# A change to a kernel

A Trainium2 kernel in raw Bass. Each change is traced through the code before it is run; then its result is given, and at the end why.

## The reference

~~~python
import numpy as np
import jax
import jax.numpy as jnp
def _softmax(x, axis=-1):
    return jax.nn.softmax(x, axis=axis)
def _gelu(x):
    return jax.nn.gelu(x, approximate=True)
def _silu(x):
    return jax.nn.silu(x)
def _sigmoid(x):
    return jax.nn.sigmoid(x)
def _layernorm(x, axis=-1, eps=1e-05):
    m = jnp.mean(x, axis=axis, keepdims=True)
    v = jnp.var(x, axis=axis, keepdims=True)
    return (x - m) / jnp.sqrt(v + eps)
def _scatter_add(tgt, idx, src, axis=0):
    return tgt.at[idx].add(src)
def _segment_sum(src, seg, n):
    return jax.ops.segment_sum(src, seg, n)
kernel_name = 'mk_metaformer_d1_conv_nchw128_r4_4e395d'
def setup_inputs(seed: int=0):
    np.random.seed(seed)
    _w = jnp.asarray
    def _rec_inputs():
        import jax
        import jax.numpy as jnp
        _gk = jax.random.key(seed)
        x = -7.109e-05 + 0.9999 * jax.random.normal(jax.random.fold_in(_gk, 1), (8, 32, 64, 64), jnp.float32)
        return x
    x = _rec_inputs()
    def _L0_conv_setup():
        import jax, jax.numpy as jnp
        import numpy as np
        HEADS = 4
        WS = 8
        EPS = 1e-06
        key = jax.random.key(seed)
        k1, k2, k3 = jax.random.split(key, 3)
        B, C, H, W = (8, 32, 64, 64)
        x = jax.random.normal(k1, (B, C, H, W), dtype=jnp.float32)
        norm_w = jnp.ones((C,), dtype=jnp.float32)
        norm_b = jnp.zeros((C,), dtype=jnp.float32)
        qkv_w = jax.random.normal(k2, (3 * C, C), dtype=jnp.float32) * C ** (-0.5)
        qkv_b = jnp.zeros((3 * C,), dtype=jnp.float32)
        proj_w = jax.random.normal(k3, (C, C), dtype=jnp.float32) * C ** (-0.5)
        proj_b = jnp.zeros((C,), dtype=jnp.float32)
        return {'x': x, 'norm_w': norm_w, 'norm_b': norm_b, 'qkv_w': qkv_w, 'qkv_b': qkv_b, 'proj_w': proj_w, 'proj_b': proj_b}
    _L0_conv_all = _L0_conv_setup()
    _L0_conv_in = {k: v for k, v in _L0_conv_all.items() if k in ('norm_w', 'norm_b', 'qkv_w', 'qkv_b', 'proj_w', 'proj_b')}
    del _L0_conv_all
    def _L0_ffn_setup():
        import jax, jax.numpy as jnp
        import numpy as np
        B, N, D, C, E, K = (8, 2048, 32, 32, 8, 2)
        key = jax.random.key(seed)
        k0, k1, k2 = jax.random.split(key, 3)
        x = jax.random.normal(k0, (B, N, D), dtype=jnp.float32)
        router_w = jax.random.normal(k1, (D, E), dtype=jnp.float32) * 0.05
        router_b = jnp.zeros((E,), dtype=jnp.float32)
        expert_w = jax.random.normal(k2, (E, D, C), dtype=jnp.float32) * (1.0 / np.sqrt(D))
        expert_b = jnp.zeros((E, C), dtype=jnp.float32)
        return {'x': x, 'router_w': router_w, 'router_b': router_b, 'expert_w': expert_w, 'expert_b': expert_b}
    _L0_ffn_all = _L0_ffn_setup()
    _L0_ffn_in = {k: v for k, v in _L0_ffn_all.items() if k in ('router_w', 'router_b', 'expert_w', 'expert_b')}
    del _L0_ffn_all
    return {'x': x, 'L0_conv_norm_w': _L0_conv_in['norm_w'], 'L0_conv_norm_b': _L0_conv_in['norm_b'], 'L0_conv_qkv_w': _L0_conv_in['qkv_w'], 'L0_conv_qkv_b': _L0_conv_in['qkv_b'], 'L0_conv_proj_w': _L0_conv_in['proj_w'], 'L0_conv_proj_b': _L0_conv_in['proj_b'], 'L0_ffn_router_w': _L0_ffn_in['router_w'], 'L0_ffn_router_b': _L0_ffn_in['router_b'], 'L0_ffn_expert_w': _L0_ffn_in['expert_w'], 'L0_ffn_expert_b': _L0_ffn_in['expert_b']}
def reference(x, L0_conv_norm_w, L0_conv_norm_b, L0_conv_qkv_w, L0_conv_qkv_b, L0_conv_proj_w, L0_conv_proj_b, L0_ffn_router_w, L0_ffn_router_b, L0_ffn_expert_w, L0_ffn_expert_b):
    import jax
    import jax.numpy as jnp
    def _L0_conv_ref(x, norm_w, norm_b, qkv_w, qkv_b, proj_w, proj_b):
        import jax, jax.numpy as jnp
        import numpy as np
        HEADS = 4
        WS = 8
        EPS = 1e-06
        B, C, H, W = x.shape
        heads, ws = (HEADS, WS)
        d = C // heads
        Nh, Nw = (H // ws, W // ws)
        scale = d ** (-0.5)
        mean = x.mean(axis=(2, 3), keepdims=True)
        var = x.var(axis=(2, 3), keepdims=True)
        xn = (x - mean) / jnp.sqrt(var + EPS)
        xn = norm_w[None, :, None, None] * xn + norm_b[None, :, None, None]
        qkv = jnp.einsum('oc,bchw->bohw', qkv_w, xn) + qkv_b[None, :, None, None]
        q, k, v = jnp.split(qkv, 3, axis=1)
        def window(t):
            t = t.reshape(B, heads, d, Nh, ws, Nw, ws)
            t = t.transpose(0, 3, 5, 1, 4, 6, 2)
            return t.reshape(B, Nh, Nw, heads, ws * ws, d)
        qw, kw, vw = (window(q), window(k), window(v))
        attn = jax.nn.softmax(jnp.einsum('...qd,...kd->...qk', qw, kw) * scale, axis=-1)
        out = jnp.einsum('...qk,...kd->...qd', attn, vw)
        out = out.reshape(B, Nh, Nw, heads, ws, ws, d)
        out = out.transpose(0, 3, 6, 1, 4, 2, 5).reshape(B, C, H, W)
        out = jnp.einsum('oc,bchw->bohw', proj_w, out) + proj_b[None, :, None, None]
        return out
    def _L0_ffn_ref(x, router_w, router_b, expert_w, expert_b):
        import jax, jax.numpy as jnp
        import numpy as np
        B, N, D, C, E, K = (8, 2048, 32, 32, 8, 2)
        router_probs = jax.nn.softmax(x @ router_w + router_b, axis=-1)
        top_p, top_i = jax.lax.top_k(router_probs, K)
        top_p = top_p / jnp.sum(top_p, axis=-1, keepdims=True)
        expert_out = jnp.einsum('bnd,edc->bnec', x, expert_w) + expert_b
        gathered = jnp.take_along_axis(expert_out, top_i[..., None], axis=2)
        return jnp.einsum('bnk,bnkc->bnc', top_p, gathered)
    def _gn(v, G=32, eps=1e-05):
        B_, C_, H_, W_ = v.shape
        g = v.reshape(B_, G, C_ // G, H_, W_)
        m = jnp.mean(g, axis=(2, 3, 4), keepdims=True)
        s = jnp.var(g, axis=(2, 3, 4), keepdims=True)
        return ((g - m) / jnp.sqrt(s + eps)).reshape(v.shape)
    def _ln_c(v, eps=1e-06):
        m = jnp.mean(v, axis=1, keepdims=True)
        s = jnp.var(v, axis=1, keepdims=True)
        return (v - m) / jnp.sqrt(s + eps)
    def _ln_t(v, eps=1e-05):
        m = jnp.mean(v, axis=-1, keepdims=True)
        s = jnp.var(v, axis=-1, keepdims=True)
        return (v - m) / jnp.sqrt(s + eps)
    def _to_tokens(v):
        B_, C_, H_, W_ = v.shape
        return v.reshape(B_, C_, H_ * W_).transpose(0, 2, 1)
    def _from_tokens(t, like):
        B_, C_, H_, W_ = like.shape
        return t.transpose(0, 2, 1).reshape(B_, C_, H_, W_)
    x = x + _L0_conv_ref(_ln_c(x), L0_conv_norm_w, L0_conv_norm_b, L0_conv_qkv_w, L0_conv_qkv_b, L0_conv_proj_w, L0_conv_proj_b)
    t = _to_tokens(x)
    t = t + _L0_ffn_ref(_ln_t(t), L0_ffn_router_w, L0_ffn_router_b, L0_ffn_expert_w, L0_ffn_expert_b)
    x = _from_tokens(t, x)
    return x
_drawn_inputs = setup_inputs
def setup_inputs(seed=0):
    import zlib
    import numpy as np
    out = dict(_drawn_inputs(seed))
    spreads = {'L0_conv_norm_w': (1.0, 0.2),
     'L0_conv_norm_b': (0.0, 0.1),
     'L0_conv_qkv_b': (0.0, 0.1),
     'L0_conv_proj_b': (0.0, 0.1),
     'L0_ffn_router_b': (0.0, 0.1),
     'L0_ffn_expert_b': (0.0, 0.1)}
    factors = {}
    for name, (base, spread) in spreads.items():
        noise = np.random.default_rng([zlib.crc32(name.encode()), seed]).standard_normal(out[name].shape)
        drawn = base * np.exp(spread * noise) if base else spread * noise
        out[name] = jnp.asarray(drawn.astype(out[name].dtype))
    for name, factor in factors.items():
        out[name] = (out[name] * factor).astype(out[name].dtype)
    return out
~~~

## The kernel

This version passes the check below. Parts that the changes do not touch are left out, as marked.

~~~python
from contextlib import ExitStack
import concourse.bass as bass
from concourse import mybir
B, C, H, W = 8, 32, 64, 64
HEADS, WS, E = 4, 8, 8
D = C // HEADS
TOK = WS * WS
NW = W // WS
P = 128
IMG = P // C
GROUPS = B // IMG
CHUNK = WS * W
BANDS = H // WS
CHUNKS = GROUPS * BANDS
QUAD = 4
QUADS = CHUNKS // QUAD
PAIRS = IMG // 2
HALVES = HEADS // 2
SPLITS = 3
SCALE = float(D) ** -0.5
EPS_CONV, EPS_FFN, EPS_INST = 1e-6, 1e-5, 1e-6
# ... lines 22 to 26 left out
FAR = -3.0e38
# ... lines 28 to 31 left out
AX = mybir.AxisListType
def metaformer_block(nc, io):
    x_v = io["x"].rearrange("(g b) c y x -> g (b c) (y x)", b=IMG)
    out_v = io["out"].rearrange("(g b) c (n y) x -> (b c) g n (y x)", b=IMG, y=WS)
    with ExitStack() as ctx:
        def sb(name, shape, dt=F32):
            return ctx.enter_context(nc.sbuf_tensor(name, shape, dt))
        def sem(name):
            return ctx.enter_context(nc.semaphore(name))
        stage = sb("stage", [P, CHUNKS * CHUNK])
        x_win = sb("x_win", [P, CHUNKS * CHUNK])
        act_all = sb("act_all", [P, CHUNKS * CHUNK])
        half = 2 * IMG * CHUNK
        q_img = stage[:, 0:half].rearrange("p (u win b t) -> p u win b t", u=2, win=NW, b=IMG)
        k_head = stage[:, half:2 * half].rearrange("p (u h n) -> p u h n", u=2, h=HEADS)
        x_rep = stage[:, :].rearrange("p (v b j n) -> p v b j n", v=2, b=IMG, j=2)
        t_norm = x_win
# ... lines 49 to 57 left out
        rstd = sb("rstd", [P, CHUNK])
        stats = sb("stats", [P, CHUNKS, 6])
        moments = sb("moments", [P, GROUPS, 2])
        inst = sb("inst", [P, 4, GROUPS])
        inst_s = sb("inst_s", [P, CHUNKS])
        inst_t = sb("inst_t", [P, CHUNKS])
        x_cur = sb("x_cur", [P, CHUNK])
        q_sb = sb("q_sb", [P, CHUNK])
# ... lines 66 to 73 left out
        gate_rows = sb("gate_rows", [P, QUADS * QUAD * CHUNK], BF16)
# ... lines 75 to 78 left out
        const, at = {}, 0
# ... lines 80 to 87 left out
        gate_in = gate_f32[:, 0:2 * IMG * P]
        gate_sel = sb("gate_sel_sb", [P, 2 * IMG * P], BF16)
        qb_scaled = sb("qb_scaled", [P, 1])
        proj_bias = sb("proj_bias", [P, 1])
        bank = [ctx.enter_context(nc.psum_tensor(f"bank{i}", [P, 512], F32)) for i in range(8)]
        x_loaded = [sem(f"x_loaded{q}") for q in range(QUADS)]
        first_loaded = sem("first_loaded")
        weights_loaded = sem("weights_loaded")
        gate_in_loaded = sem("gate_in_loaded")
        filled = sem("filled")
        x_win_ready = sem("x_win_ready")
# ... lines 99 to 101 left out
        ln1, ln2 = norm_sems("ln1"), norm_sems("ln2")
        stats_done = sem("stats_done")
        inst_step = sem("inst_step")
        inst_std = sem("inst_std")
        affine_ready = sem("affine_ready")
        bias_ps = sem("bias_ps")
        biases_ready = sem("biases_ready")
# ... lines 109 to 112 left out
        q_done = sem("q_done")
        k_done = sem("k_done")
        v_done = sem("v_done")
        q_masks = sem("q_masks")
# ... lines 117 to 140 left out
        XC, NORMED, X2, SH, EXP, OT, SC, Y, SUM, OUT, ONE = 2, 2, 3, 2, 2, 2, 2, 4, 2, 2, 1
# ... lines 142 to 144 left out
        def _(sp):
            per = BANDS // QUAD
            for q in range(QUADS):
                sp.dma_start(stage[:, q * QUAD * CHUNK:(q + 1) * QUAD * CHUNK],
                             x_v[q // per, :, (q % per) * QUAD * CHUNK:(q % per + 1) * QUAD * CHUNK]
                             ).then_inc(x_loaded[q], 16)
            def move_gates(ats):
                for j, at in enumerate(ats):
                    for s in range(SPLITS):
                        sp.dma_start(gate_rows[32 * s:32 * s + 32, bass.ds(at, CHUNK)],
                                     gate_parts[32 * j:32 * j + 32, s, :]).then_inc(gates_in[j], 16)
            def repeat_tokens(at, pair):
                for b in range(IMG):
                    for e in range(IMG):
                        sp.dma_start(x_rep[32 * e:32 * e + 32, pair, b, :, :].rearrange("p j n -> p (j n)"),
                                     t_norm[32 * b:32 * b + 32, bass.ds(at, 2 * CHUNK)]).then_inc(x_rep_in[pair], 16)
            first = [j * CHUNK for j in range(QUAD)]
# ... lines 162 to 167 stand in the diff
                used0 = sp.snap(q * QUAD + (2 + SUM))
                split, used1 = sp.snap(q * GATE_OPS + (2 * GATE_OPS + ONE)), sp.snap(q * QUAD + (4 + SUM))
                ats = [sp.snap(q * (QUAD * CHUNK) + (QUAD + j) * CHUNK) for j in range(QUAD)]
                sp.wait_ge(summed, used0)
                repeat_tokens(ats[0], 0)
                sp.wait_ge(gate_step, split)
                move_gates(ats)
                sp.wait_ge(summed, used1)
                repeat_tokens(ats[2], 1)
        @block.gpsimd
# ... lines 178 to 189 stand in the diff
                    pool.tensor_copy(
# ... lines 191 to 196 stand in the diff
                        c = i * (2 * QUAD) + (u * QUAD + j)
                        pool.wait_ge(summed, c + 1 + SUM)
                        pool.dma_start(out_v[:, bass.ds(i, 1), u * QUAD + j, :].rearrange("p a n -> p (a n)"),
# ... lines 200 to 210 stand in the diff
            for j in range(QUAD):
# ... lines 212 to 224 stand in the diff
            nc.scalar.activation(target[:, bass.ds(c * CHUNK, CHUNK)], bank[j % 2][:, :], ACT.Copy)
            if j == 0:
                act.wait_ge(sems["var_ps"], quad + ONE)
            nc.scalar.activation(squares[:, j, :], bank[j % 2][:, :], ACT.Square).then_inc(sems["squared"], 1)
        def deviations(act, sems, quad, eps, at=2):
            act.wait_ge(sems["var_ps"], quad + (1 + ONE))
            act.wait_ge(sems["rstd_ready"], quad + ONE)
            nc.scalar.activation(std[:, :], bank[at][:, :], ACT.Sqrt, bias=eps).then_inc(sems["std_ready"], 1)
        def reciprocals(dve, sems, quad):
            dve.wait_ge(sems["std_ready"], quad + (1 + ONE))
            dve.wait_ge(sems["rstd_ps"], quad * QUAD + ONE)
            nc.vector.reciprocal(rstd[:, :], std[:, :]).then_inc(sems["rstd_ready"], 1)
        def normalise(dve, sems, quad, j, target, banks):
            c = quad * QUAD + j
            at = bass.ds(c * CHUNK, CHUNK)
            dve.wait_ge(sems["rstd_ps"], c + (1 + ONE))
            nc.vector.tensor_tensor(target[:, at], target[:, at], bank[banks[j % len(banks)]][:, :],
                                    ALU.mult).then_inc(sems["normed"], 1)
        LN1_BANKS, LN2_BANKS, LN2_FIRST = (3, 4), (3, 0, 1), (3, 1, 2)
        @block.tensor
        def _(pe):
            for s, k in ((proj_ps, ONE), (ln1["var_ps"], ONE), (ln2["var_ps"], ONE),
# ... lines 247 to 271 stand in the diff
                nc.tensor.matmul(bank[0][:, :], const["c_wq"][:, :], x_cur[:, :],
                                 start=True, stop=True).then_inc(q_ps, 1)
            def keys(m):
# ... lines 275 to 282 stand in the diff
                                                x_cur[:, w * TOK:w * TOK + TOK], const["c_wv"][:, hl, :],
                                                start=True, stop=True)
                last.then_inc(v_ps, 1)
            def score(m, u, w):
                if w == 0:
                    pe.wait_ge(q_masks, m + 1)
                    pe.wait_ge(k_masks, m + 1)
                pe.wait_ge(shifted_done, m * NW + (w + 1))
                for p in range(PAIRS):
                    last = nc.tensor.matmul(bank[2 + w % 2][:, p * 256:p * 256 + 256],
                                            q_img[:, u, w, 2 * p:2 * p + 2, :].rearrange("p b t -> p (b t)"),
                                            k_head[:, u, :, w * TOK:w * TOK + TOK], start=True, stop=True)
                last.then_inc(score_ps, 1)
            def turn(n, w):
                pe.wait_ge(shifted_done, n * NW + (w + 1 + SH))
                pe.wait_ge(exp_done, n * NW + (w + 1))
                for k in range(PAIRS * HALVES):
                    last = nc.tensor.transpose(bank[4 + w % 2][:, k * P:k * P + P],
                                               shifted[:, w % 4, k * P:k * P + P], const["c_ident"][:, :])
                last.then_inc(turned_ps, 1)
            def weigh(n, u, w):
                if w == 0:
                    pe.wait_ge(v_done, n * 2 + 2)
                if w % 4 == 0:
                    pe.wait_ge(o_turned, n * 2 + (w // 4 + 1))
                pe.wait_ge(exp_done, n * NW + (w + 1 + EXP))
                for b in range(IMG):
                    for hh in range(HALVES):
                        at, k = hh * 256 + (w % 4) * TOK, (b // 2) * HALVES + hh
                        last = nc.tensor.matmul(
                            bank[6 + w // 4][32 * b:32 * b + 32, at:at + TOK],
                            v_cols[:, u, (w * IMG + b) * HALVES + hh, :, :, :].rearrange("p b n d -> p (b n d)"),
                            probs[:, w % 4, k * P + (b % 2) * TOK:k * P + (b % 2) * TOK + TOK],
                            start=True, stop=True)
                last.then_inc(pv_ps, 1)
            def project(n, k_waits):
                pe.wait_ge(o_back, n * 2 + 2)
# ... lines 320 to 327 stand in the diff
                    if not final:
                        if w == 1:
                            queries(m + 1)
                        if w == 2:
                            keys(m + 1)
                    if w >= 2:
                        turn(m, w - 2)
                    elif not first:
                        turn(m - 1, w - 2 + NW)
                    if w >= 3:
                        weigh(m, u, w - 3)
                    elif not first:
                        weigh(m - 1, 1 - u, w - 3 + NW)
                    if w == 4 and not final:
                        values(m + 1)
                    if final and w == 1:
                        pe.wait_ge(x2_done, CHUNKS - 2 + X2)
                    if final and w == 2:
                        pe.wait_ge(v_done, CHUNKS * 2)
                    if final and 1 <= w < 1 + QUAD:
                        centre(pe, ln2, 0, w - 1, tokens)
                    if final and w == 5:
# ... lines 350 to 359 stand in the diff
                chunk(i * 2 + 2, 0)
            chunk(CHUNKS - 1, 1, final=True)
            turn(CHUNKS - 1, NW - 2)
            weigh(CHUNKS - 1, 1, NW - 3)
            turn(CHUNKS - 1, NW - 1)
            weigh(CHUNKS - 1, 1, NW - 2)
            for j in range(3):
# ... lines 367 to 380 stand in the diff
                pe.wait_ge(scaled_done, (quad * QUAD + j) * 8 + (k + 1))
                nc.tensor.matmul(bank[4 + k % 2][:, :], gate_sel[:, k * P:(k + 1) * P], gate_rows[:, bass.ds(at, CHUNK)],
                                 start=True, stop=True).then_inc(gate_ps, 1)
            def expert(quad, j, k):
                eh, b = k // IMG, k % IMG
                pe.wait_ge(scaled_done, (quad * QUAD + j) * 8 + (k + 1 + SC))
                nc.tensor.matmul(bank[6 + j % 2][32 * b:32 * b + 32, :], const["c_we"][:, eh, :],
# ... lines 388 to 402 stand in the diff
                    pe.wait_ge(summed, quad * QUAD + (j + 1))
                    nc.tensor.matmul(bank[6 + j % 2][:, :], const["c_eb"][:, j, :],
                                     gate_f32[:, bass.ds(quad * CHUNK, CHUNK)],
                                     start=True, stop=False, skip_group_check=True)
                    for k in range(2 * IMG):
# ... lines 408 to 410 left out
                        if norm_next:
# ... lines 412 to 415 left out
            pe.wait_ge(x2_done, CHUNKS - 1 + X2)
            project(CHUNKS - 1, CHUNKS)
            pe.wait_ge(x2_done, CHUNKS + X2)
# ... lines 419 to 426 left out
            with pe.Fori(0, QUADS - 2) as q:
                mixture(q, norm_next=True)
            mixture(QUADS - 2)
            mixture(QUADS - 1)
        @block.scalar
        def _(act):
            for sems in (ln1, ln2):
                act.sem_inc(sems["squared"], XC)
                act.sem_inc(sems["std_ready"], ONE)
            act.sem_inc(exp_done, EXP)
            act.dma_start(weights[:, 0:first_cols], io["weights"][:, 0:first_cols]).then_inc(first_loaded, 16)
# ... lines 438 to 453 stand in the diff
                                     ).then_inc(x_cur_ready, 1)
            def copy_queries(m):
                act.wait_ge(q_ps, m + 1)
                act.wait_ge(q_masks, m)
                nc.scalar.activation(q_sb[:, :], bank[0][:, :], ACT.Identity, bias=qb_scaled[:, 0:1],
                                     scale=SCALE).then_inc(q_done, 1)
            def copy_keys(m):
                act.wait_ge(k_ps, m + 1)
# ... lines 462 to 467 stand in the diff
                one = nc.scalar.activation(k_head[:, u, h, :], k_sb[:, :], ACT.Copy,
                                           scale=const["c_masks"][:, IMG + h:IMG + h + 1])
                if h == HEADS - 1:
                    one.then_inc(k_masks, 1)
            def copy_values(m, u):
                act.wait_ge(v_ps, m + 1)
                for hl in range(2):
                    nc.scalar.activation(v_cols[64 * hl:64 * hl + 64, u, :, hl, 0, :],
                                         bank[1][64 * hl:64 * hl + 64, :].rearrange("p (g d) -> p g d", d=D),
                                         ACT.Copy).then_inc(v_done, 1)
            def exps(n, w):
                act.wait_ge(turned_ps, n * NW + (w + 1))
                nc.scalar.activation(probs[:, w % 4, :], bank[4 + w % 2][:, :], ACT.Exp).then_inc(exp_done, 1)
            def chunk(m, u, first=False, final=False):
                for w in range(NW):
                    if w >= 2:
                        exps(m, w - 2)
                    elif not first:
                        exps(m - 1, w - 2 + NW)
                    if not final:
                        if w == 0:
                            current(m + 1)
                        if w == 1:
# ... lines 491 to 513 stand in the diff
                chunk(i * 2 + 2, 0)
            chunk(CHUNKS - 1, 1, final=True)
            exps(CHUNKS - 1, NW - 2)
            exps(CHUNKS - 1, NW - 1)
            def layer_norm(quad):
                for j in range(QUAD):
                    square(act, ln2, quad, j, t_norm)
                deviations(act, ln2, quad, const["c_eps"][:, 1:2])
# ... lines 522 to 529 stand in the diff
            gate_exps(QUADS - 1)
        @block.vector
        def _(dve):
            for s, k in ((ln1["normed"], NORMED), (ln2["normed"], NORMED), (x2_done, X2), (o_turned, OT),
# ... lines 534 to 585 stand in the diff
                nc.vector.tensor_reduce(neg_max[:, w % 4, :], t, AX.X, ALU.max, negate=True).then_inc(max_done, 1)
                dve.wait_ge(max_done, m * NW + (w + 1))
                nc.vector.tensor_tensor(shifted[:, w % 4, :].rearrange("p (g k) -> p g k", k=TOK), t,
                                        neg_max[:, w % 4, :].unsqueeze(2).to_broadcast([P, PAIRS * HEADS, TOK]),
                                        ALU.add).then_inc(shifted_done, 1)
            def outputs(n, hf):
                dve.wait_ge(pv_ps, n * NW + (4 * hf + 4))
                t = o_tok[:, hf, :, :]
                nc.vector.transpose(t.rearrange("p g c -> p (g c)"), bank[6 + hf][:, :]).then_inc(o_turned, 1)
# ... lines 595 to 598 left out
                for p in range(PAIRS):
                    last = nc.vector.tensor_tensor(
# ... lines 601 to 604 left out
                last.then_inc(o_normed, 1)
# ... lines 606 to 609 left out
            def residual(n):
                dve.wait_ge(proj_ps, n + 1 + ONE)
                at = bass.ds(n * CHUNK, CHUNK)
                nc.vector.scalar_tensor_tensor(out=act_all[:, at], in0=bank[0][:, :], scalar=proj_bias[:, 0:1],
                                               in1=x_win[:, at], op0=ALU.add, op1=ALU.add).then_inc(x2_done, 1)
# ... lines 615 to 631 stand in the diff
                chunk(i * 2 + 2, 0)
            chunk(CHUNKS - 1, 1, final=True)
            reciprocals(dve, ln2, 0)
            residual(CHUNKS - 2)
            for j in range(QUAD):
                normalise(dve, ln2, 0, j, t_norm, LN2_FIRST)
            outputs(CHUNKS - 1, 0)
            outputs(CHUNKS - 1, 1)
            residual(CHUNKS - 1)
# ... lines 641 to 647 left out
            def gates(quad, n, first=False):
# ... lines 649 to 652 left out
                if n == 0:
                    one = v.tensor_scalar(logit, bank[2][:, :], const["c_rb"][:, 0:1], None, ALU.add)
                elif n == 1:
                    one = v.transpose(logit_t, logit)
                elif n == 2:
                    one = v.tensor_reduce(small[:, best, :], g(logit_t), AX.X, ALU.max)
                elif n == 3:
                    one = v.tensor_tensor(g(g_a), g(logit_t), wide(best), ALU.is_equal)
                elif n == 4:
                    one = v.tensor_tensor(g(g_b), g(g_a), rank8, ALU.mult)
                elif n == 5:
                    one = v.tensor_reduce(small[:, best_rank, :], g(g_b), AX.X, ALU.max)
                elif n == 6:
                    one = v.tensor_tensor(g(g_mask1), g(g_b), wide(best_rank), ALU.is_equal)
                elif n == 7:
                    one = v.scalar_tensor_tensor(out=g_rest, in0=g_mask1, scalar=FAR, in1=logit_t,
# ... lines 669 to 681 left out
                elif n == 14:
                    dve.wait_ge(gate_exp, quad + 1)
                    one = v.tensor_scalar(small[:, total, :], small[:, e_gap, :], 1.0, None, ALU.add)
                elif n == 15:
                    one = v.reciprocal(small[:, p_best, :], small[:, total, :])
                elif n == 16:
                    one = v.tensor_tensor(small[:, p_second, :], small[:, e_gap, :], small[:, p_best, :], ALU.mult)
                elif n == 17:
                    one = v.tensor_tensor(g(g_a), g(g_mask1), wide(p_best), ALU.mult)
                elif n == 18:
                    one = v.tensor_tensor(g(g_b), g(g_mask2), wide(p_second), ALU.mult)
                elif n == 19:
                    one = v.tensor_tensor(gate_t, g_a, g_b, ALU.add)
                elif n == 20:
                    one = v.transpose(g_rest, gate_t)
                elif n == 21:
                    one = v.tensor_copy(gate_f32[:, bass.ds(quad * CHUNK, CHUNK)], g_rest)
                elif n == 22:
# ... lines 700 to 702 left out
                    one = v.tensor_copy(gate_parts[:, 0, :], g_rest)
                elif n == 23:
                    one = v.tensor_tensor(g_a, g_rest, gate_parts[:, 0, :], ALU.subtract)
                elif n == 24:
                    one = v.tensor_copy(gate_parts[:, 1, :], g_a)
                else:
                    one = v.tensor_tensor(gate_parts[:, 2, :], g_a, gate_parts[:, 1, :], ALU.subtract)
                one.then_inc(gate_step, 1)
            def mixture(quad, gate_next=False, norm_next=False):
                for j in range(QUAD):
# ... lines 713 to 715 left out
                    for k in range(2 * IMG):
                        n = j * 2 * IMG + k
                        dve.wait_ge(gate_ps, c * 8 + (k + 1))
                        dve.wait_ge(y_step, c * 8 + (k + 1))
                        nc.vector.tensor_tensor(scaled[:, k % 4, :], x_rep[:, j // 2, k % IMG, j % 2, :],
# ... lines 721 to 730 stand in the diff
                        out_sb[:, j % 2, :].rearrange("p (y win x) -> p win y x", win=NW, y=WS),
# ... lines 732 to 744 stand in the diff
            mixture(QUADS - 1)
def _layout(i):
    import numpy as np
# ... lines 748 to 766 left out
    spread = np.zeros((QUAD, IMG, E, QUAD, IMG, C), f)
    router = np.zeros((IMG, C, QUAD, QUAD, IMG, E), f)
# ... lines 769 to 785 left out
        "c_eps": np.tile(np.array([EPS_CONV, EPS_FFN, EPS_INST], f), (P, 1)),
# ... lines 787 to 792 left out
        "c_router": router.reshape(P, QUAD, P), "c_rb": np.tile(w["ffn_router_b"], P // E).reshape(P, 1),
# ... lines 794 to 812 left out
~~~

## The check

Each version is built for the chip and then run in the instruction-level simulator with its race detector on. The run must end, and the outputs must be finite and agree with the reference within bounds. A version can fail by a data race, a semaphore race, a deadlock, NaN or inf, wrong values, a read of memory that it has not written, or a refusal by the build. The simulator fills memory that was never written with NaN and refuses most reads of bytes that still belong to an earlier tile.

## Change 1, to the kernel above

~~~diff
--- before.py
+++ after.py
@@ -162,6 +162,7 @@
             sp.wait_ge(ln2["normed"], QUAD + NORMED)
             repeat_tokens(first[0], 0)
             repeat_tokens(first[2], 1)
+            sp.wait_ge(filled, 4)
             sp.wait_ge(gate_step, GATE_OPS + ONE)
             move_gates(first)
             with sp.Fori(0, QUADS - 1) as q:
@@ -178,12 +179,11 @@
         def _(pool):
             pool.sem_inc(out_free, OUT)
             pool.memset(v_flat, 0.0).then_inc(filled, 1)
-            pool.memset(gate_rows[:, :], 0.0).then_inc(filled, 1)
-            pool.wait_ge(filled, 2)
+            pool.wait_ge(filled, 1)
             for b in range(2):
                 pool.memset(v_cols[b * 64:b * 64 + 64, :, :, b, 1, :].rearrange("p u g d -> p (u g) d"),
                             1.0).then_inc(filled, 1)
-                pool.wait_ge(filled, 3 + b)
+                pool.wait_ge(filled, 2 + b)
             for q in range(QUADS):
                 pool.wait_ge(x_loaded[q], 16)
                 with pool.Fori(q * QUAD, (q + 1) * QUAD) as c:
@@ -191,6 +191,7 @@
                         x_win[:, bass.ds(c * CHUNK, CHUNK)].rearrange("p (win y x) -> p win y x", win=NW, y=WS),
                         stage[:, bass.ds(c * CHUNK, CHUNK)].rearrange("p (y win x) -> p win y x", win=NW, y=WS),
                     ).then_inc(x_win_ready, 1)
+            pool.memset(gate_rows[:, :], 0.0).then_inc(filled, 1)
             with pool.Fori(0, QUADS // 2) as i:
                 for u in range(2):
                     for j in range(QUAD):
@@ -200,11 +201,16 @@
                                        out_sb[:, j % 2, :]).then_inc(stored, 16)
                         pool.wait_ge(stored, c * 16 + 16)
                         pool.sem_inc(out_free, 1)
-        def centre(pe, sems, quad, j, source):
+        def cols(half):
+            return slice(0, CHUNK) if half is None else slice(half * CHUNK // 2, (half + 1) * CHUNK // 2)
+        def centre(pe, sems, quad, j, source, half=None):
             c = quad * QUAD + j
-            pe.wait_ge(sems["squared"], c + 1)
-            nc.tensor.matmul(bank[j % 2][:, :], const["c_centre"][:, :], source(c),
-                             start=True, stop=True).then_inc(sems["centred_ps"], 1)
+            if half != 1:
+                pe.wait_ge(sems["squared"], c + 1)
+            one = nc.tensor.matmul(bank[j % 2][:, cols(half)], const["c_centre"][:, :], source(c, half),
+                                   start=True, stop=True)
+            if half != 0:
+                one.then_inc(sems["centred_ps"], 1)
         def variances(pe, sems, quad, at=2):
             pe.wait_ge(sems["std_ready"], quad + ONE)
             pe.wait_ge(sems["squared"], quad * QUAD + (QUAD + XC))
@@ -212,13 +218,16 @@
                 last = nc.tensor.matmul(bank[at][32 * j:32 * j + 32, :], const["c_mean"][:, :], squares[:, j, :],
                                         start=True, stop=True)
             last.then_inc(sems["var_ps"], 1)
-        def spread(pe, sems, quad, j, banks):
+        def spread(pe, sems, quad, j, banks, half=None):
             c = quad * QUAD + j
             if j == 0:
                 pe.wait_ge(sems["rstd_ready"], quad + (1 + ONE))
-            pe.wait_ge(sems["normed"], c + (1 + NORMED - len(banks)))
-            nc.tensor.matmul(bank[banks[j % len(banks)]][:, :], const["c_spread"][:, j, :], rstd[:, :],
-                             start=True, stop=True).then_inc(sems["rstd_ps"], 1)
+            if half != 1:
+                pe.wait_ge(sems["normed"], c + (1 + NORMED - len(banks)))
+            one = nc.tensor.matmul(bank[banks[j % len(banks)]][:, cols(half)], const["c_spread"][:, j, :],
+                                   rstd[:, cols(half)], start=True, stop=True)
+            if half != 0:
+                one.then_inc(sems["rstd_ps"], 1)
         def square(act, sems, quad, j, target):
             c = quad * QUAD + j
             act.wait_ge(sems["centred_ps"], c + 1)
@@ -247,25 +256,24 @@
                          (ln1["rstd_ps"], ONE), (ln2["rstd_ps"], ONE)):
                 pe.sem_inc(s, k)
             pe.sem_inc(y_step, Y)
-            def natural(c):
+            def natural(c, half):
                 return stage[:, bass.ds(c * CHUNK, CHUNK)].rearrange("p (y win x) -> p win y x", win=NW, y=WS)
             pe.wait_ge(first_loaded, 16)
-            pe.wait_ge(x_loaded[0], 16)
-            for j in range(QUAD):
-                centre(pe, ln1, 0, j, natural)
+            for q in range(2):
+                pe.wait_ge(x_loaded[q], 16)
+                for j in range(QUAD):
+                    centre(pe, ln1, q, j, natural)
+                variances(pe, ln1, q)
+            for q in range(2, QUADS):
+                pe.wait_ge(x_loaded[q], 16)
+            with pe.Fori(0, QUADS - 2) as q:
+                for j in range(QUAD):
+                    spread(pe, ln1, q, j, LN1_BANKS)
+                    centre(pe, ln1, q + 2, j, natural)
+                variances(pe, ln1, q + 2)
             pe.wait_ge(weights_loaded, 16)
             nc.tensor.matmul(bank[7][:, 0:1], const["c_wp"][:, :], const["c_vb"][:, :],
                              start=True, stop=True).then_inc(bias_ps, 1)
-            variances(pe, ln1, 0)
-            for q in range(1, QUADS):
-                pe.wait_ge(x_loaded[q], 16)
-            with pe.Fori(0, QUADS - 1) as q:
-                for j in range(QUAD):
-                    spread(pe, ln1, q, j, LN1_BANKS)
-                    centre(pe, ln1, q + 1, j, natural)
-                variances(pe, ln1, q + 1)
-            for j in range(QUAD):
-                spread(pe, ln1, QUADS - 1, j, LN1_BANKS)
             def queries(m):
                 pe.wait_ge(x_cur_ready, m + 1)
                 pe.wait_ge(x2_done, m + 1)
@@ -275,8 +283,9 @@
                 pe.wait_ge(q_done, m + 1)
                 nc.tensor.matmul(bank[0][:, :], const["c_wk"][:, :], x_cur[:, :],
                                  start=True, stop=True).then_inc(k_ps, 1)
-            def values(m):
-                pe.wait_ge(v_done, m * 2)
+            def values(m, first=False):
+                if not first:
+                    pe.wait_ge(v_done, m * 2)
                 for w in range(NW):
                     for hl in range(2):
                         last = nc.tensor.matmul(bank[1][64 * hl:64 * hl + 64, w * 64:w * 64 + 64],
@@ -320,8 +329,9 @@
                 pe.wait_ge(k_done, k_waits)
                 nc.tensor.matmul(bank[0][:, :], const["c_wp"][:, :], o_chan[:, :],
                                  start=True, stop=True).then_inc(proj_ps, 1)
-            def tokens(c):
-                return act_all[:, bass.ds(c * CHUNK, CHUNK)]
+            def tokens(c, half):
+                at = cols(half)
+                return act_all[:, bass.ds(c * CHUNK + at.start, at.stop - at.start)]
             def chunk(m, u, first=False, final=False):
                 for w in range(NW):
                     score(m, u, w)
@@ -350,10 +360,14 @@
                         variances(pe, ln2, 0, at=1)
                     if w == 6 and not first:
                         project(m - 1, CHUNKS if final else m + 2)
+            for j in range(QUAD):
+                spread(pe, ln1, QUADS - 2, j, LN1_BANKS)
+            queries(0)
+            for j in range(QUAD):
+                spread(pe, ln1, QUADS - 1, j, LN1_BANKS)
+            keys(0)
+            values(0, first=True)
             pe.wait_ge(biases_ready, 1)
-            queries(0)
-            keys(0)
-            values(0)
             chunk(0, 0, first=True)
             with pe.Fori(0, CHUNKS // 2 - 1) as i:
                 chunk(i * 2 + 1, 1)
@@ -367,14 +381,15 @@
                 spread(pe, ln2, 0, j, LN2_FIRST)
             weigh(CHUNKS - 1, 1, NW - 1)
             spread(pe, ln2, 0, 3, LN2_FIRST)
-            def router(quad, j):
-                if j == 0:
+            def router(quad, j, half=None):
+                if j == 0 and half != 1:
                     pe.wait_ge(ln2["normed"], quad * QUAD + (QUAD + NORMED))
                     pe.wait_ge(ln2["std_ready"], quad + (1 + ONE))
-                one = nc.tensor.matmul(bank[2][:, :], const["c_router"][:, j, :],
-                                       t_norm[:, bass.ds((quad * QUAD + j) * CHUNK, CHUNK)],
+                at = cols(half)
+                one = nc.tensor.matmul(bank[2][:, at], const["c_router"][:, j, :],
+                                       t_norm[:, bass.ds((quad * QUAD + j) * CHUNK + at.start, at.stop - at.start)],
                                        start=(j == 0), stop=(j == QUAD - 1), skip_group_check=True)
-                if j == QUAD - 1:
+                if j == QUAD - 1 and half != 0:
                     one.then_inc(logits_ps, 1)
             def spread_gates(quad, j, k):
                 at = (quad * QUAD + j) * CHUNK
@@ -388,15 +403,15 @@
                                  scaled[:, k % 4, :], start=False, stop=(eh == 1),
                                  skip_group_check=True).then_inc(y_step, 1)
             def next_norm(quad, at):
-                if at in (1, 3, 5, 7):
-                    centre(pe, ln2, quad, at // 2, tokens)
+                if at < 2 * QUAD:
+                    centre(pe, ln2, quad, at // 2, tokens, half=at % 2)
                 if at == 9:
                     pe.wait_ge(gate_step, (quad - 1) * GATE_OPS + (1 + ONE))
                     variances(pe, ln2, quad)
-                if at in (15, 17, 19, 21):
-                    spread(pe, ln2, quad, (at - 15) // 2, LN2_BANKS)
-                if at in (24, 26, 28, 30):
-                    router(quad, (at - 24) // 2)
+                if 0 <= at - 13 < 2 * QUAD:
+                    spread(pe, ln2, quad, (at - 13) // 2, LN2_BANKS, half=(at - 13) % 2)
+                if 0 <= at - 23 < 2 * QUAD:
+                    router(quad, (at - 23) // 2, half=(at - 23) % 2)
             def mixture(quad, norm_next=False):
                 for j in range(QUAD):
                     pe.wait_ge(gates_in[j], quad * (SPLITS * 16) + SPLITS * 16)
@@ -438,16 +453,18 @@
             act.dma_start(weights[:, first_cols:], io["weights"][:, first_cols:]).then_inc(weights_loaded, 16)
             act.dma_start(gate_in, io["gate_sel"]).then_inc(gate_in_loaded, 16)
             act.wait_ge(first_loaded, 16)
-            for j in range(QUAD):
-                square(act, ln1, 0, j, act_all)
-            deviations(act, ln1, 0, const["c_eps"][:, 0:1])
-            with act.Fori(0, QUADS - 1) as q:
+            def first_norm(quad):
                 for j in range(QUAD):
-                    square(act, ln1, q + 1, j, act_all)
-                deviations(act, ln1, q + 1, const["c_eps"][:, 0:1])
-            act.wait_ge(inst_step, 2)
-            nc.scalar.activation(inst[:, 0, :], moments[:, :, 1], ACT.Sqrt, bias=const["c_eps"][:, 2:3]
-                                 ).then_inc(inst_std, 1)
+                    square(act, ln1, quad, j, act_all)
+                deviations(act, ln1, quad, const["c_eps"][:, 0:1])
+            first_norm(0)
+            first_norm(1)
+            with act.Fori(0, QUADS - 2) as q:
+                first_norm(q + 2)
+            def instance_deviation(g):
+                act.wait_ge(inst_step, g * 4 + 1)
+                nc.scalar.activation(inst[:, 0, g:g + 1], moments[:, g, 1:2], ACT.Sqrt, bias=const["c_eps"][:, 2:3]
+                                     ).then_inc(inst_std, 1)
             def current(m):
                 nc.scalar.activation(x_cur[:, :], act_all[:, bass.ds(m * CHUNK, CHUNK)], ACT.Identity,
                                      bias=inst_t[:, bass.ds(m, 1)], scale=inst_s[:, bass.ds(m, 1)]
@@ -462,6 +479,13 @@
                 act.wait_ge(k_masks, m)
                 nc.scalar.activation(k_sb[:, :], bank[0][:, :], ACT.Identity,
                                      bias=const["c_kb"][:, 0:1]).then_inc(k_done, 1)
+            def mask_queries(m, u, b):
+                if b == 0:
+                    act.wait_ge(q_done, m + 1)
+                one = nc.scalar.activation(q_img[:, u, :, b, :], q_sb[:, :].rearrange("p (win t) -> p win t", win=NW),
+                                           ACT.Copy, scale=const["c_masks"][:, b:b + 1])
+                if b == IMG - 1:
+                    one.then_inc(q_masks, 1)
             def mask_keys(m, u, h):
                 if h == 0:
                     act.wait_ge(k_done, m + 1)
@@ -491,23 +515,30 @@
                             copy_queries(m + 1)
                         if w == 2:
                             copy_keys(m + 1)
-                        if 3 <= w < 3 + HEADS:
-                            mask_keys(m + 1, 1 - u, w - 3)
-                        if w == 5:
+                        for k in range(2):
+                            if w in (3, 4):
+                                mask_queries(m + 1, 1 - u, 2 * (w - 3) + k)
+                            if w in (5, 6):
+                                mask_keys(m + 1, 1 - u, 2 * (w - 5) + k)
+                        if w == 7:
                             copy_values(m + 1, 1 - u)
                     if final and 1 <= w < 1 + QUAD:
                         square(act, ln2, 0, w - 1, t_norm)
                     if final and w == 6:
                         deviations(act, ln2, 0, const["c_eps"][:, 1:2], at=1)
+            instance_deviation(0)
             act.wait_ge(affine_ready, 1)
             current(0)
             copy_queries(0)
+            act.wait_ge(x_win_ready, CHUNKS)
+            for b in range(IMG):
+                mask_queries(0, 0, b)
             copy_keys(0)
-            act.wait_ge(x_win_ready, CHUNKS)
             for h in range(HEADS):
                 mask_keys(0, 0, h)
-            act.wait_ge(filled, 4)
+            act.wait_ge(filled, 3)
             copy_values(0, 0)
+            instance_deviation(1)
             chunk(0, 0, first=True)
             with act.Fori(0, CHUNKS // 2 - 1) as i:
                 chunk(i * 2 + 1, 1)
@@ -522,8 +553,8 @@
             def gate_exps(quad):
                 act.wait_ge(gate_step, quad * GATE_OPS + (10 + ONE))
                 nc.scalar.activation(small[:, 5, :], small[:, 4, :], ACT.Exp).then_inc(gate_exp, 1)
+            layer_norm(1)
             gate_exps(0)
-            layer_norm(1)
             with act.Fori(0, QUADS - 2) as q:
                 layer_norm(q + 2)
                 gate_exps(q + 1)
@@ -534,52 +565,51 @@
                          (shifted_done, SH), (scaled_done, SC), (summed, SUM), (gate_step, ONE),
                          (ln1["rstd_ready"], ONE), (ln2["rstd_ready"], ONE)):
                 dve.sem_inc(s, k)
-            dve.wait_ge(weights_loaded, 16)
-            dve.wait_ge(gate_in_loaded, 16)
-            nc.vector.tensor_scalar(qb_scaled[:, :], const["c_qb"][:, :], SCALE, None, ALU.mult)
-            nc.vector.tensor_copy(gate_sel[:, :], gate_in)
-            dve.wait_ge(bias_ps, 1)
-            nc.vector.tensor_tensor(proj_bias[:, :], bank[7][:, 0:1], const["c_pb"][:, :],
-                                    ALU.add).then_inc(biases_ready, 1)
             def statistics(quad):
                 for j in range(QUAD):
                     c = quad * QUAD + j
                     dve.wait_ge(ln1["normed"], c + (1 + NORMED))
                     nc.vector.bn_stats(stats[:, bass.ds(c, 1), :].rearrange("p a s -> p (a s)"),
                                        act_all[:, bass.ds(c * CHUNK, CHUNK)]).then_inc(stats_done, 1)
-            reciprocals(dve, ln1, 0)
-            with dve.Fori(0, QUADS - 1) as q:
-                for j in range(QUAD):
-                    normalise(dve, ln1, q, j, act_all, LN1_BANKS)
-                statistics(q)
-                reciprocals(dve, ln1, q + 1)
-            for j in range(QUAD):
-                normalise(dve, ln1, QUADS - 1, j, act_all, LN1_BANKS)
-            statistics(QUADS - 1)
-            dve.wait_ge(stats_done, CHUNKS)
-            for g in range(GROUPS):
+            def instance_norm(g):
+                dve.wait_ge(stats_done, (g + 1) * BANDS)
                 nc.vector.bn_aggr(moments[:, g, :], stats[:, g * BANDS:(g + 1) * BANDS, :]
                                   .rearrange("p n s -> p (n s)")).then_inc(inst_step, 1)
-            dve.wait_ge(inst_std, 1)
-            nc.vector.reciprocal(inst[:, 1, :], inst[:, 0, :]).then_inc(inst_step, 1)
-            dve.wait_ge(inst_step, 3)
-            nc.vector.tensor_scalar(inst[:, 2, :], inst[:, 1, :], const["c_nw"][:, 0:1], None,
-                                    ALU.mult).then_inc(inst_step, 1)
-            dve.wait_ge(inst_step, 4)
-            nc.vector.tensor_tensor(inst[:, 3, :], moments[:, :, 0], inst[:, 2, :], ALU.mult).then_inc(inst_step, 1)
-            dve.wait_ge(inst_step, 5)
-            for g in range(GROUPS):
+                dve.wait_ge(inst_std, g + 1)
+                nc.vector.reciprocal(inst[:, 1, g:g + 1], inst[:, 0, g:g + 1]).then_inc(inst_step, 1)
+                dve.wait_ge(inst_step, g * 4 + 2)
+                nc.vector.tensor_scalar(inst[:, 2, g:g + 1], inst[:, 1, g:g + 1], const["c_nw"][:, 0:1], None,
+                                        ALU.mult).then_inc(inst_step, 1)
+                dve.wait_ge(inst_step, g * 4 + 3)
+                nc.vector.tensor_tensor(inst[:, 3, g:g + 1], moments[:, g, 0:1], inst[:, 2, g:g + 1],
+                                        ALU.mult).then_inc(inst_step, 1)
+                dve.wait_ge(inst_step, g * 4 + 4)
                 at = slice(g * BANDS, (g + 1) * BANDS)
                 nc.vector.tensor_copy(inst_s[:, at], inst[:, 2, g:g + 1].to_broadcast([P, BANDS]))
-                last = nc.vector.tensor_scalar(inst_t[:, at], inst[:, 3, g:g + 1].to_broadcast([P, BANDS]),
-                                               -1.0, const["c_nb"][:, 0:1], ALU.mult, ALU.add)
-            last.then_inc(affine_ready, 1)
-            def mask_queries(m, u, b):
-                dve.wait_ge(q_done, m + 1)
-                one = nc.vector.tensor_scalar(q_img[:, u, :, b, :], q_sb[:, :].rearrange("p (win t) -> p win t", win=NW),
-                                              const["c_masks"][:, b:b + 1], None, ALU.mult)
-                if b == IMG - 1:
-                    one.then_inc(q_masks, 1)
+                nc.vector.tensor_scalar(inst_t[:, at], inst[:, 3, g:g + 1].to_broadcast([P, BANDS]),
+                                        -1.0, const["c_nb"][:, 0:1], ALU.mult, ALU.add).then_inc(affine_ready, 1)
+            def first_norm(quad):
+                for j in range(QUAD):
+                    normalise(dve, ln1, quad, j, act_all, LN1_BANKS)
+            reciprocals(dve, ln1, 0)
+            with dve.Fori(0, QUADS - 2) as q:
+                first_norm(q)
+                reciprocals(dve, ln1, q + 1)
+                statistics(q)
+            dve.wait_ge(weights_loaded, 16)
+            nc.vector.tensor_scalar(qb_scaled[:, :], const["c_qb"][:, :], SCALE, None, ALU.mult)
+            instance_norm(0)
+            first_norm(QUADS - 2)
+            reciprocals(dve, ln1, QUADS - 1)
+            statistics(QUADS - 2)
+            first_norm(QUADS - 1)
+            dve.wait_ge(bias_ps, 1)
+            nc.vector.tensor_tensor(proj_bias[:, :], bank[7][:, 0:1], const["c_pb"][:, :],
+                                    ALU.add).then_inc(biases_ready, 1)
+            statistics(QUADS - 1)
+            instance_norm(1)
+            dve.wait_ge(gate_in_loaded, 16)
+            nc.vector.tensor_copy(gate_sel[:, :], gate_in)
             def shift(m, w):
                 dve.wait_ge(score_ps, m * NW + (w + 1))
                 t = bank[2 + w % 2][:, :].rearrange("p (g k) -> p g k", k=TOK)
@@ -615,17 +645,12 @@
             def chunk(m, u, first=False, final=False):
                 for w in range(NW):
                     shift(m, w)
-                    if 3 <= w < 3 + IMG and not final:
-                        mask_queries(m + 1, 1 - u, w - 3)
                     if w == 3 and not first:
                         outputs(m - 1, 1)
                     if w == NW - 1 and not final:
                         if not first:
                             residual(m - 1)
                         outputs(m, 0)
-            dve.wait_ge(x_win_ready, CHUNKS)
-            for b in range(IMG):
-                mask_queries(0, 0, b)
             chunk(0, 0, first=True)
             with dve.Fori(0, CHUNKS // 2 - 1) as i:
                 chunk(i * 2 + 1, 1)
@@ -721,10 +746,10 @@
                                                 bank[4 + k % 2][:, :], ALU.mult).then_inc(scaled_done, 1)
                         if gate_next and n < GATE_OPS:
                             gates(quad + 1, n)
-                        if norm_next and n == 12:
+                        if norm_next and n == 11:
                             reciprocals(dve, ln2, quad + 2)
-                        if norm_next and n in (16, 18, 20, 22):
-                            normalise(dve, ln2, quad + 2, (n - 16) // 2, t_norm, LN2_BANKS)
+                        if norm_next and n in (15, 17, 19, 21):
+                            normalise(dve, ln2, quad + 2, (n - 15) // 2, t_norm, LN2_BANKS)
                     dve.wait_ge(y_step, c * 8 + (8 + Y))
                     dve.wait_ge(out_free, c + 1)
                     nc.vector.tensor_tensor(
@@ -732,13 +757,12 @@
                         bank[6 + j % 2][:, :].rearrange("p (win y x) -> p win y x", win=NW, y=WS),
                         act_all[:, bass.ds(c * CHUNK, CHUNK)].rearrange("p (win y x) -> p win y x", win=NW, y=WS),
                         ALU.add).then_inc(summed, 1)
-            def layer_norm(quad):
-                reciprocals(dve, ln2, quad)
-                for j in range(QUAD):
-                    normalise(dve, ln2, quad, j, t_norm, LN2_BANKS)
             for n in range(GATE_OPS):
                 gates(0, n, first=True)
-            layer_norm(1)
+                if n == 9:
+                    reciprocals(dve, ln2, 1)
+                if 13 <= n < 13 + QUAD:
+                    normalise(dve, ln2, 1, n - 13, t_norm, LN2_BANKS)
             with dve.Fori(0, QUADS - 2) as q:
                 mixture(q, gate_next=True, norm_next=True)
             mixture(QUADS - 2, gate_next=True)
~~~

### Trace

1. The diff, in order.
 - SP: adds `sp.wait_ge(filled, 4)` before `move_gates(first)`.
 - Pool: the `gate_rows` memset moves behind the `x_win` copies, and the `filled` waits become 1, 2, 3.
 - `cols(half)` is new. `centre` and `spread` take `half` (banks 0/1, and 3/4, 3/0/1 or 3/1/2).
 - PE prologue: two quads go ahead, the loop has QUADS - 2 trips, the `weights_loaded` wait and bank 7 matmul come after it, and `queries(0)` sits between spreads.
 - `values(first)` and `tokens(c, half)` change.
 - `router(half)` writes bank 2, and `next_norm` has new slots.
 - ACT: `first_norm`, `instance_deviation(g)`, and `mask_queries` moved here from DVE. `copy_values` goes to w=7, and `layer_norm(1)` comes before `gate_exps(0)`.
 - DVE: per-group `instance_norm`, constants prepared later, and moved reciprocals and normalises.

2. Does `filled` still mean the right bytes? It goes v_flat 1, ones 2 and 3, gate_rows 4, with Pool waiting for 3 before the fourth. ACT's `filled >= 3` covers `v_cols`. SP's `filled >= 4` comes before any gate DMA, and PE follows `gates_in`. Closed by that SP line.

3. Do the ln1 counts run? QUADS is 4.
 - `centre` c=0,1 use the seed XC=2, and c=2 needs one square. `variances(0)` needs squared 6. `variances(1)` needs std_ready 2, given by `deviations(0)`.
 - `deviations(1)` needs rstd_ready 2 (reciprocal 0). Reciprocal 1 needs std_ready 3 and rstd_ps 5, after the four quad-0 spreads. In the PE loop, q=0 makes var 2 (std_ready 3) and q=1 makes var 3 (std_ready 4).
 - `deviations(3)` needs rstd_ready 4, which is reciprocal 2 at the end of the DVE loop.
 
 So ACT reaches `instance_deviation(0)` while DVE waits in `instance_norm(0)`. No cycle.

4. Do the instance counts agree? For g=0, `stats_done` 8 comes from quads 0 and 1. `inst_step` goes 1 (aggr), 2, 3, 4, with waits 1, 2, 3, 4. For g=1 it goes 5 to 8. `affine_ready` 1 is incremented after `inst_s` and `inst_t` for chunks 0 to 7. `current(8)` reads the second half with no wait for 2. By then ACT has passed `exps(0, 0)`, which needs turned_ps, which needs `shift(0, 0)` on DVE, behind `instance_norm(1)`. Ordered.

5. Is `queries(0)` safe between spreads? Spread quad 2 needs rstd_ready 4, and c=11 needs normed 12, which is c=9 normalised. `queries(0)` waits x_cur_ready 1, after every ACT square and `deviations(3)`, so banks 0, 1 and 2 are free. Spread quad 3 needs rstd_ready 5, from reciprocal 3, which needs rstd_ps 13. That is available after the quad-2 spreads. `biases_ready` follows `first_norm(3)` on DVE, so the scores in bank 3 and turns in bank 4 come after the last normalise read. Closed.

6. Are c_mean and c_spread loaded before the moved `weights_loaded` wait? PE now has only `first_loaded` there. The value of `first_cols` and the column order are left out, so nothing printed shows a fault.

7. Does `mask_queries` on ACT overwrite live `q_img`? For `mask_queries(m+1, 1-u)` at w=3, ACT has already done `exps(m, 1)`, so `turn(m, 1)` has run on PE after all of `score(m-1)`. For m=0, `q_img` aliases `stage`: x_win_ready 16 covers Pool, and the finished squares cover PE's `natural` reads. q_masks has ACT as its only incrementer. `activation` Copy with a [P, 1] scale is the form `mask_keys` has. `copy_values` at w=7 comes later than `weigh(m-1, 1-u, 7)`, which PE does in chunk m at w=2 before the turns that ACT's exps need. Closed.

8. Are the halves of `centre` legal? At j=0, half 0 writes bank 0 columns 0:256 with start=True, and half 1 writes 256:512 with start=True. The Trainium skill's PSUM page says `first_mm` clears written bits, not data, over the whole 2 KiB bank on the quadrants written. Nothing accumulates onto either half, so both stay intact, and `centred_ps` is incremented on the second. Fine.

9. `spread` in halves: at=13 to 20, one start=True matmul per half, nothing accumulated. DVE normalises at n=15, 17, 19, 21 after PE slots 14, 16, 18, 20. Spread j=3 (bank 3, at=19) needs normalise j=0, at n=15. Fine.

10. Does the same splitting hold for `router`, which does accumulate over j in bank 2? The flag is `start=(j == 0)`, and the output is `bank[2][:, at]`, all 128 partitions. The slots are:
 - at=23: j=0, columns 0:256, start=True. Bits set, data = product 0.
 - at=24: j=0, columns 256:512, start=True. This clears the bits of the whole bank in all four quadrants, columns 0:256 included, then sets only 256:512.
 - at=25: j=1, columns 0:256, start=False. The bits are clear, so it overwrites product 0 and sets them.
 - at=26: j=1, columns 256:512, start=False, bits set, adds.
 - at=27 to 30: j=2 and 3 add in both halves.
 
 Columns 0:256 end as products 1+2+3 and columns 256:512 as 0+1+2+3. Before, one start=True over 512 columns began the group, so no bits were cleared midway. `skip_group_check=True` turns off the check that might object.

11. Does the lost product matter? Router weights are laid out `(IMG, C, QUAD, QUAD, IMG, E)`, viewed as `[P, QUAD, P]`: slice j places its logits in the 32 partitions of token chunk j. Product 0 carries the logits of chunk j=0, and the j=1 to 3 slices serve other quadrants. So partitions 0:32, columns 0:256 lose their token-dependent logits. `gates(quad, 0)` adds only `c_rb`, and every such token picks experts by the bias alone. The result is finite, since softmax over two biases is ordinary.

12. Which quads does it hit? `mixture(q, norm_next=True)` for q=0, 1 handles the norm of quads 2 and 3. Half of one chunk in each, for all four images of the group, gets wrong experts and gate weights. The error is of the size of the expert output, far above rounding.

13. Remaining places. `variances` at=9 waits for gates(quad-1, 0), which frees bank 2. In the DVE gate loop, reciprocal 1 at n=9 needs ACT's `layer_norm(1)`, now ahead of `gate_exps(0)`, and n=14 needs that exp, whose input is ready after n=10. No cycle.

14. Weighing: the waits trace cleanly. The one unseen matter is the extent of `first_cols`. The router's second start in bank 2 acts on every schedule, raises no error and yields finite wrong routing. The forecast is wrong values.

Verdict before the run: it gives wrong values (chance of passing: 6 in 100).

### Result

The version gave wrong values.

~~~text
output 0 (8, 32, 64, 64): relative error 1.643e-01 (under 2e-2 is asked for); farthest at (5, 31, 0, 10): -2.5057244300842285 for 1.774827480316162
~~~

## Trying a fix

Step 10 found the fault. The farthest point (5, 31, 0, 10) is chunk 8, quad 2, j=0, column 66 of the window order, inside the lost columns 0:256. One start can open bank 2 for both halves; `centre` and `spread` accumulate nothing and need no change.

~~~diff
--- before.py
+++ after.py
@@ -389,5 +389,5 @@
                 one = nc.tensor.matmul(bank[2][:, at], const["c_router"][:, j, :],
                                        t_norm[:, bass.ds((quad * QUAD + j) * CHUNK + at.start, at.stop - at.start)],
-                                       start=(j == 0), stop=(j == QUAD - 1), skip_group_check=True)
+                                       start=(j == 0 and half != 1), stop=(j == QUAD - 1), skip_group_check=True)
                 if j == QUAD - 1 and half != 0:
                     one.then_inc(logits_ps, 1)
~~~

At at=23 the start clears the bits of all of bank 2 and writes columns 0:256. At at=24 columns 256:512 still have clear bits, so the matmul without start overwrites the old variances or logits. Slots 25 to 30 then add in both halves. Calls with `half=None` keep their start. No count or wait changes. The remaining risk is a second fault hidden behind the wrong values; the traced waits make that unlikely. Chance of passing: 94 in 100.

The patched version passed the check.

The run confirms that one start per quad, given by the first `router` matmul issued, is enough in the simulator; the patched version was not run on a chip. The patch cures the fault: `half == 1` at j=0 now finds clear bits and overwrites. It adds no wait and gives up no part of the change. The order of the `router` slots in `next_norm` is another place where it could be mended. The single hunk was tested alone.

## Why change 1 failed

The Trainium skill's PSUM page gives the deciding rule: a first matmul clears the written bits, not the data, of the whole 2 KiB bank on the quadrants it writes, whichever columns it covers. A later matmul without start then overwrites where the bit is clear. Before the change, j=0 was one matmul over all 512 columns, so no second start fell inside the group. The page measured the clearing on trn2, so a chip would give wrong numbers without an error (not run).

The trace in hindsight. The forecast was right, by the true cause, which step 10 decided. One slip, in step 13: "whose input is ready after n=10". `gate_exps(0)` waits for `gate_step` 11, and with the seed of ONE that is met after n=9. The conclusion drawn there stands. Step 11 rests on left-out lines that fill `router`; the error's place supports its reading. Step 6's doubt about `first_cols` is settled for the simulator by the patched version, which keeps that order.

To carry over. When an accumulating PSUM matmul is split into column parts of one bank, list the issue order and check that no part's start=True falls inside another part's unfinished group on the same quadrants.
